# A change to a kernel

A Trainium2 kernel in raw Bass. Each change is traced through the code before it is run; then its result is given, and at the end why.

## The inputs

From the reference program:

~~~python
kernel_name = 'mk_gps_d2_gnn_r64_843e61'
~~~

The reference program's inputs, by name, type and shape:

~~~text
x: float32 [128, 768]
src: int32 [2048]
dst: int32 [2048]
L0_gnn_W1: float32 [768, 6144]
L0_gnn_a_src1: float32 [8, 768]
L0_gnn_a_dst1: float32 [8, 768]
L0_gnn_b1: float32 [6144]
L0_gnn_W2: float32 [6144, 768]
L0_gnn_a_src2: float32 [1, 768]
L0_gnn_a_dst2: float32 [1, 768]
L0_gnn_b2: float32 [768]
L0_mix_Wqkv: float32 [2304, 768]
L0_mix_Wp: float32 [768, 768]
L0_mix_bp: float32 [768]
L0_mix_w_q: float32 [12, 64]
L0_mix_w_k: float32 [12, 64]
L0_ffn_w_router: float32 [8, 768]
L0_ffn_expert_bias: float32 [8]
L0_ffn_Wg: float32 [8, 1536, 768]
L0_ffn_Wu: float32 [8, 1536, 768]
L0_ffn_Wd: float32 [8, 768, 1536]
L0_ffn_sg: float32 [1536, 768]
L0_ffn_su: float32 [1536, 768]
L0_ffn_sd: float32 [768, 1536]
L1_gnn_W1: float32 [768, 256]
L1_gnn_a_src1: float32 [4, 64]
L1_gnn_a_dst1: float32 [4, 64]
L1_gnn_b1: float32 [256]
L1_gnn_W2: float32 [256, 256]
L1_gnn_a_src2: float32 [1, 256]
L1_gnn_a_dst2: float32 [1, 256]
L1_gnn_b2: float32 [256]
L1_gnn_Wm1: float32 [256, 256]
L1_gnn_bm1: float32 [256]
L1_gnn_Wm2: float32 [256, 768]
L1_gnn_bm2: float32 [768]
L1_mix_w_qkv: float32 [768, 2304]
L1_mix_w_proj: float32 [768, 768]
L1_mix_b_proj: float32 [768]
L1_ffn_P: float32 [8, 768, 16]
L1_ffn_C: float32 [8, 64, 16]
L1_ffn_W1: float32 [8, 64, 16, 32]
L1_ffn_b1: float32 [8, 64, 32]
L1_ffn_W2: float32 [8, 64, 32, 16]
L1_ffn_b2: float32 [8, 64, 16]
L1_ffn_G1: float32 [128, 256]
L1_ffn_g1b: float32 [256]
L1_ffn_G2: float32 [256, 768]
L1_ffn_g2b: float32 [768]
~~~

## The kernel

This version passes the check below. Parts that the changes do not touch are left out, as marked.

~~~python
from contextlib import ExitStack
import concourse.bass as bass
from concourse import mybir
P = 128
N = 128
D = 768
KD = D // P
HALF = D // 2
SLOT = 3072
R = 6
S = 3
H0 = 8
# ... lines 13 to 26 left out
AX = mybir.AxisListType.X
# ... lines 28 to 38 left out
UNITS = 32
# ... lines 40 to 66 left out
def build(nc, x_d, src_d, dst_d, stream_d, small_d, wqb_d, wk_d, rows_d, ga_d, brow_d, wsm_d, w13_d, out_d):
    with ExitStack() as ctx:
        def sb(name, shape, dt=F32):
            return ctx.enter_context(nc.sbuf_tensor(name, shape, dt))
        def sem(name):
            return ctx.enter_context(nc.semaphore(name))
        ps = ctx.enter_context(nc.psum_tensor("ps", [P, 8, 512], F32))
# ... lines 74 to 82 left out
        ident = sb("ident", [P, P])
# ... lines 84 to 96 left out
        gz = sb("gz", [P, 1536])
# ... lines 98 to 114 left out
        edg = stat[:, 96:128]
        awt = sb("awt", [12, P])
        wkb = gz[:, 384:384 + D]
        zt1, ATs, dg = gz[:, 0:P], gz[:, P:2 * P], gz[:, 2 * P:3 * P]
        hsf = hsb[:].rearrange("p a n -> p (a n)")
        by_t = lambda t: t.bitcast(BF16).rearrange("p (t n) -> p t n", t=8)
        soh = [by_t(hsf[:, 0:512]), by_t(hsf[:, 512:1024])]
        doh = [by_t(hsf[:, 1024:1536]), by_t(yb[:, 0:512])]
        asb = [hsf[:, 0:FB], hsf[:, FB:2 * FB]]
        hhb = [gz[:, 0:FB], gz[:, FB:2 * FB]]
        L1Z, L1D, L1AT = gz[:, 0:512], gz[:, 512:1024], gz[:, 1024:1536]
        gT, gT2 = yb[:, 0:256], yb[:, 256:512]
        fT = yb[:, 512:768]
        xTf = hTs
        a_rows = ((hTs[:], gqm[:]), (pa[:, 0:D], wkb))
        oT5 = qkv[:, D:D + P]
        xT5 = gz[:, 1152:1152 + P]
        yT, k2 = hsb[:, 0, :], hsb[:, 1, :]
        wsm = qkv[:, 0:1024]
        zz, zTs = hsb[:, 1, 0:512], gqm[:, 256:384]
        scs, se, ww = ps[:, 4, :], gz[:, 512:1024], gz[:, 1024:1536]
        def part_of(c, a, n):
            return raw[:, c % R, a:a + n]
        PW, B2, CST = part_of(L1 + 6, FP, D), part_of(L1 + 6, FB2, P), part_of(L1 + 6, FCST, 1)
        CB, G1 = part_of(L1 + 7, FCC, 512), part_of(L1 + 7, FG1, 512)
        W2 = [part_of(L1 + 8, FW2[0], 1024), part_of(L1 + 11, FW2[1], 1024)]
        G2 = part_of(L1 + 11, FG2, 2 * D)
        w1 = [part_of(L1 + 6, 0, 2048), part_of(L1 + 7, 0, 2048), part_of(L1 + 8, 0, 2048), qkv[:, 0:2048]]
        hg = raw[:, (L1 + 9) % R:(L1 + 9) % R + 2, :].rearrange("p s c -> p (s c)")
        wcat, taken = part_of(L1 + 7, 0, 1024), part_of(L1 + 7, 1024, 512)
        whf = whi[:].rearrange("p s c -> p (s c)")
        w_ab = [whf[:, 2048 * p:2048 * (p + 1)] for p in range(4)]
        z_ab = whf[:, 8192:9216]
        wlf = wlo[:].rearrange("p s c -> p (s c)")
        expand, wTs = wlf[:, 0:2048], wlf[:, 2048:3072]
        tail_h, tail_l = (t[:].rearrange("p b n -> p (b n)")[:, 0:FB] for t in (xTh, xTl))
        wTf = eb[:, 0:512]
        sent_to = [part_of(L1 + 8, 512 * i, 512) for i in range(PLACES)]
# ... lines 153 to 158 stand in the diff
        used = sem("used")
        x_in = [sem("x_in_first"), sem("x_in_second")]
        first_in = {c: sem(f"first_in{c}") for c in HALVED}
        pieces_in = [sem("pieces_in0"), sem("pieces_in1")]
        xf_pro_ready = [sem("xf_pro_first"), sem("xf_pro_second")]
        xT5_ready = sem("xT5_ready")
        first_hi = sem("first_hi")
        first_lo = sem("first_lo")
        xf0_ready = sem("xf0_ready")
        cnt_ready = sem("cnt_ready")
        g_out = sem("g_out")
        al_ready = sem("al_ready")
        ffn_out = sem("ffn_out")
        tail_copied = sem("tail_copied")
        tail_ready = sem("tail_ready")
        edges_in = sem("edges_in")
        small_in = sem("small_in")
        wq_in = sem("wq_in")
        wk_in = sem("wk_in")
        brow_in = sem("brow_in")
        row_in = [sem("row_in_even"), sem("row_in_odd")]
        row_free = sem("row_free")
        ga_in = sem("ga_in")
        out_in = sem("out_in")
        pool_chain = sem("pool_chain")
        consts = sem("consts")
        dve_chain = sem("dve_chain")
        onehots = sem("onehots")
        count_out = sem("count_out")
        ln_var = sem("ln_var")
        ln_rstd = sem("ln_rstd")
        xn_ready = sem("xn_ready")
        xT_out = sem("xT_out")
        xTh_ready = sem("xTh_ready")
        xTl_ready = sem("xTl_ready")
        qkv_copied = sem("qkv_copied")
        mix_pe = sem("mix_pe")
        mix_dve = sem("mix_dve")
# ... lines 197 to 231 left out
        hTh_ready = sem("hTh_ready")
        hTl_ready = sem("hTl_ready")
        bias_out = sem("bias_out")
        bias_added = sem("bias_added")
        xf_ready = [sem("xf_first"), sem("xf_second")]
        gh_out = sem("gh_out")
        gh_copied = sem("gh_copied")
        wsm_in = sem("wsm_in")
        w13_in = sem("w13_in")
        block_out = sem("block_out")
        spread4_out = sem("spread4_out")
        AT4_out = sem("AT4_out")
        AT4_copied = sem("AT4_copied")
        agg4_out = sem("agg4_out")
        relu_ready = sem("relu_ready")
        g4_out = sem("g4_out")
        mlp_out = sem("mlp_out")
        squares = sem("squares")
        q_copied = sem("q_copied")
        q_squared = sem("q_squared")
        k_squared = sem("k_squared")
        norms_ready = sem("norms_ready")
        wy_ready = sem("wy_ready")
        y4_ready = sem("y4_ready")
        w1_rounded = sem("w1_rounded")
        w_ab_ready = sem("w_ab_ready")
        z_cleared = sem("z_cleared")
        fold_ready = sem("fold_ready")
        expand_ready = sem("expand_ready")
        zT_out = sem("zT_out")
        zT_copied = sem("zT_copied")
        z_out = sem("z_out")
        zh_ready = sem("zh_ready")
        zz_ready = sem("zz_ready")
        zz_out = sem("zz_out")
        z_ab_ready = sem("z_ab_ready")
        scores_out = sem("scores_out")
        top_ready = sem("top_ready")
        se_ready = sem("se_ready")
# ... lines 271 to 276 stand in the diff
        f_out = sem("f_out")
        f_gelu = sem("f_gelu")
        hid_out = sem("hid_out")
        gelu_done = sem("gelu_done")
        Y_out = sem("Y_out")
        spread_out = sem("spread_out")
        wTf_out = sem("wTf_out")
        wTf_copied = sem("wTf_copied")
        sent_in = [sem(f"sent_in{i}") for i in range(PLACES)]
        weighted = sem("weighted")
        def onehot_of(a):
            return (iota[:].unsqueeze(1).broadcast_to([P, 8, P]), edg[:, a:a + 8].unsqueeze(2).broadcast_to([P, 8, P]))
        def wait(eng, s, v):
            if not (isinstance(v, int) and v <= 0):
                eng.wait_ge(s, v)
        class Chain:
            def __init__(self, eng, s):
                self.eng, self.s, self.base, self.k = eng, s, 0, 0
            def link(self, ins):
                self.k += 1
                ins.then_inc(self.s, 1)
                self.eng.wait_ge(self.s, self.base + self.k)
        block = ctx.enter_context(nc.Block())
        @block.sync
        def _(sp):
            def load(c, k, land_extra=0):
                n = chunk_len(k)
                sp.dma_start(raw[:, k % R, 0:n], stream_d[c, :, 0:n] if isinstance(c, int)
                             else stream_d[bass.ds(c, 1), :, 0:n].rearrange("a p n -> (a p) n")).then_inc(landed[k % R], 16)
            def load_halves(c):
                a = SLOT // 2
                sp.dma_start(raw[:, c % R, 0:a], stream_d[c, :, 0:a]).then_inc(first_in[c], 16)
                sp.dma_start(raw[:, c % R, a:SLOT], stream_d[c, :, a:SLOT]).then_inc(landed[c % R], 16)
            for half in range(2):
                sp.dma_start(xres[:, half * HALF:(half + 1) * HALF], x_d[:, half * HALF:(half + 1) * HALF]).then_inc(x_in[half], 16)
            for i in range(3):
                sp.dma_start(raw[:, 0, i * PIECE:(i + 1) * PIECE], stream_d[0, :, i * PIECE:(i + 1) * PIECE]).then_inc(
                    pieces_in[i] if i < 2 else landed[0], 16)
                if i == 0:
# ... lines 316 to 387 left out
            for i, u in enumerate(SENT):
# ... lines 389 to 392 left out
                sp.dma_start(sent_to[i % PLACES], rows.unsqueeze(1).broadcast_to([4, 32, 512])).then_inc(sent_in[i % PLACES], 16)
# ... lines 394 to 398 left out
        def _(pool):
            ch = Chain(pool, pool_chain)
            ch.link(nc.gpsimd.memset(ident[:], 0.0))
            nc.gpsimd.affine_select(out=ident[:], in_=ident[:], compare_op=ALU.not_equal, fill=1.0, base=0,
# ... lines 403 to 423 left out
        def _(act):
# ... lines 425 to 432 left out
            def copy(out, in_, s):
                nc.scalar.activation(out, in_, ACT.Copy).then_inc(s, 1)
            def xT_hi(n):
                for half in range(2):
                    act.wait_ge(xT_out, 2 * n - 1 + half)
                    copy(xTh[:, 3 * half:3 * half + 3, :].rearrange("p b n -> p (b n)"), ps[:, 2 + half, 0:HALF], xTh_ready)
            def xT_first(n):
                act.wait_ge(xT_out, 2 * n - 1)
                copy(xTf[:, 0:HALF], ps[:, 2, 0:HALF], xf_ready[0])
            def x_copy(n, b0):
                for half in range(2):
                    act.wait_ge(stats_read, 2 * n - 3 + half)
                    copy(xres[:, half * HALF:(half + 1) * HALF], ps[:, b0 + half, 0:HALF], x_copied)
            def qkv_copy(i, bank):
                act.wait_ge(used, i + 1)
                n = 512 if i < 4 else 256
                copy(qkv[:, 512 * i:512 * i + n], ps[:, bank, 0:n], qkv_copied)
            def mix_softmax(n):
                act.wait_ge(mix_dve, n)
                nc.scalar.activation(awt[:], ps[0:12, 5, 128:256], ACT.Exp, bias=mst[0:12, 1:2], scale=0.125,
                                     accum_out=mst[0:12, 2:3]).then_inc(mix_act, 1)
            def h_copy(h, d, part, s, v):
# ... lines 455 to 457 left out
                copy(hsb[:, d, 512 * part:512 * part + n], ps[:, part, 0:n], h_copied)
            def soft_exp(n):
                act.wait_ge(score_ready, n)
                nc.scalar.activation(zt1, zt1, ACT.Exp, bias=nm[:, 0:1]).then_inc(exp_done, 1)
            def AT_copy(n):
                act.wait_ge(AT_out, n)
                copy(ATs, ps[:, 4, 128:256], AT_copied)
            def hT_copy(h):
                act.wait_ge(hT_out, h + 1)
                wait(act, al_out, h)
                copy(hTs[:, 0:512], ps[:, 7, :], hT_copied)
                copy(hTs[:, 512:768], ps[:, 4, 256:512], hT_copied)
            def elu_exp(n):
                wait(act, oTl_ready, n - 1)
                for bank in range(2):
                    act.wait_ge(agg_out if bank else agg_first, n)
                    for f, to in ((ACT.Exp, eb), (ACT.Relu, yb)):
# ... lines 475 to 489 left out
            def hi_half(c, half):
# ... lines 491 to 496 left out
                copy(whi[:, c % S, a], raw[:, c % R, a], hi_ready if half else first_hi)
# ... lines 498 to 501 left out
            copy(xTf[:, 0:HALF], ps[:, 2, 0:HALF], xf_pro_ready[0])
            for half in range(2):
                act.wait_ge(xf_pro_ready[half], 1)
                copy(xTh[:, 3 * half:3 * half + 3, :].rearrange("p b n -> p (b n)"), ps[:, 2 + half, 0:HALF], xTh_ready)
            act.wait_ge(landed[0], 16)
            copy(whi[:, 0, 2 * PIECE:SLOT], raw[:, 0, 2 * PIECE:SLOT], hi_ready)
            copy(xT5, xTf[:, 5 * P:D], xT5_ready)
# ... lines 509 to 522 left out
            copy(mixa, ps[:, 5, 256:268], mix_act)
# ... lines 524 to 531 left out
            copy(mixa, ps[:, 5, 256:268], mix_act)
# ... lines 533 to 537 left out
            copy(whi[:, 10 % S, halves2[1]], raw[:, 10 % R, halves2[1]], hi_ready)
# ... lines 539 to 561 left out
            copy(xTh[:].rearrange("p b n -> p (b n)")[:, 0:512], ps[:, 7, :], mix_act)
            copy(xTh[:].rearrange("p b n -> p (b n)")[:, 512:768], ps[:, 2, 0:256], mix_act)
# ... lines 564 to 582 left out
            copy(hsb[:, 0, 0:HALF], ps[:, 5, 0:HALF], g_copied)
            his(32)
            act.wait_ge(al_ready, 1)
            copy(hsb[:, 0, HALF:D], ps[:, 6, 0:HALF], g_copied)
# ... lines 587 to 591 left out
            copy(whi[:, 33 % S, halves2[1]], raw[:, 33 % R, halves2[1]], hi_ready)
            xT_hi(2)
            for half in range(2):
                act.wait_ge(xTl_ready, 3 + half)
                copy(xTf[:, half * HALF:(half + 1) * HALF], ps[:, 2 + half, 0:HALF], xf0_ready)
            his(34)
            act.wait_ge(rscore, 1)
            nc.scalar.activation(stat[:, 128:136], stat[:, 128:136], ACT.Exp, bias=nm[:, 0:1],
# ... lines 600 to 604 left out
            def hT_hi(j, free):
                act.wait_ge(T_out, j + 1)
                act.wait_ge(used, free)
                copy(oTh[:, 0:FB], ps[:, 4, :], hTh_ready)
# ... lines 609 to 626 left out
            copy(tail_h, ps[:, 4, :], tail_copied)
# ... lines 628 to 632 left out
            def q_square(bank, n, at, done):
                act.wait_ge(block_out, done)
                copy(yT[:, at:at + n], ps[:, bank, 0:n], q_copied)
# ... lines 636 to 639 left out
            def w1_round(p):
# ... lines 641 to 644 left out
                copy(w_ab[p], w1[p], w1_rounded)
            x_copy(3, 5)
            xT_first(3)
            act.wait_ge(gh_out, 1)
            copy(gqm[:, 0:256], ps[:, 5, 0:256], gh_copied)
            act.wait_ge(score_ready, 10)
            for h in range(4):
                nc.scalar.activation(L1Z[:, h * P:(h + 1) * P], L1Z[:, h * P:(h + 1) * P], ACT.Exp,
                                     bias=nm[:, h:h + 1]).then_inc(exp_done, 1)
            q_square(0, 512, 0, 4)
            q_square(1, 256, 512, 6)
            act.wait_ge(AT4_out, 1)
            copy(L1AT, ps[:, 6, :], AT4_copied)
            relu2(gT, 0, "gb1", agg4_out, 1)
            w1_round(0)
            act.wait_ge(g4_out, 1)
            copy(gqm[:, 256:512], ps[:, 5, 256:512], gh_copied)
            w1_round(1)
            act.wait_ge(score_ready, 11)
            nc.scalar.activation(L1Z[:, 0:P], L1Z[:, 0:P], ACT.Exp, bias=nm[:, 0:1]).then_inc(exp_done, 1)
            k_square(2, 512, 0, 10)
            act.wait_ge(AT4_out, 2)
            copy(L1AT[:, 0:P], ps[:, 6, 0:P], AT4_copied)
            k_square(3, 256, 512, 12)
            relu2(gT, 0, "gb2", agg4_out, 2)
            w1_round(2)
            relu2(gT2, 256, "bm1", mlp_out, 1)
            act.wait_ge(fold_ready, 1)
            copy(expand.rearrange("p (m h) -> p m h", h=32), fold.unsqueeze(2).broadcast_to([P, 64, 32]), expand_ready)
            w1_round(3)
            x_copy(4, 2)
            xT_first(4)
            act.wait_ge(z_out, 1)
            z3 = ps[:, 0, 0:P].rearrange("p (s r) -> p s r", r=16)
            zz4 = zz.rearrange("p (s q r) -> p s q r", s=8, q=4)
            for q in (0, 2):
                copy(zz4[:, :, q, :].bitcast(F32R), z3, zh_ready)
            act.wait_ge(zz_out, 1)
            act.wait_ge(z_cleared, 1)
            for half in range(2):
# ... lines 685 to 692 stand in the diff
                act.wait_ge(hid_out, u + 1)
# ... lines 694 to 711 stand in the diff
                                     bias=sm("fg1b")[:, b:b + 1]).then_inc(f_gelu, 1)
        @block.vector
        def _(dve):
            ch = Chain(dve, dve_chain)
            link = ch.link
            V = nc.vector
            def lo(c, k, n=None):
                n = n or split_len(k)
                dve.wait_ge(hi_ready, c + 1)
                V.tensor_tensor(wlo[:, k % S, 0:n], raw[:, k % R, 0:n], whi[:, k % S, 0:n].bitcast(F32),
                                ALU.subtract).then_inc(lo_ready, 1)
            def los(c):
                lo(c, c)
            def stats_half(half):
                return V.bn_stats(bst[:, 6 * half:6 * half + 6], xres[:, half * HALF:(half + 1) * HALF])
            def bank_stats(n, b0, s, v):
                for half in range(2):
                    dve.wait_ge(s, v + half)
                    V.bn_stats(bst[:, 6 * half:6 * half + 6], ps[:, b0 + half, 0:HALF]).then_inc(stats_read, 1)
                dve.wait_ge(stats_read, 2 * n - 2)
            def layernorm(n):
                link(V.bn_aggr(mv, bst))
                V.tensor_scalar(veps, mv[:, 1:2], EPS, None, ALU.add).then_inc(ln_var, 1)
                dve.wait_ge(ln_rstd, n)
                for half in range(2):
                    a = slice(half * HALF, (half + 1) * HALF)
                    wait(dve, x_copied, 2 * n - 3 + half if n > 1 else 0)
                    V.tensor_scalar(xn[:, a], xres[:, a], mv[:, 0:1], rstd, ALU.subtract, ALU.mult).then_inc(xn_ready, 1)
            def xT_lo(n):
                for half in range(2):
                    dve.wait_ge(xTh_ready, 2 * n - 1 + half)
                    b3 = slice(3 * half, 3 * half + 3)
                    V.tensor_tensor(xTl[:, b3, :].rearrange("p b n -> p (b n)"), ps[:, 2 + half, 0:HALF],
                                    xTh[:, b3, :].bitcast(F32).rearrange("p b n -> p (b n)"),
                                    ALU.subtract).then_inc(xTl_ready, 1)
            def xT_second(n):
                dve.wait_ge(xT_out, 2 * n)
                V.tensor_copy(xTf[:, HALF:D], ps[:, 3, 0:HALF]).then_inc(xf_ready[1], 1)
            def add_bias(n, b0):
                dve.wait_ge(bias_out, n)
                V.tensor_tensor(xres[:].rearrange("p (a n) -> p a n", a=2), ps[:, b0:b0 + 2, 0:HALF],
                                xres[:].rearrange("p (a n) -> p a n", a=2), ALU.add).then_inc(bias_added, 1)
# ... lines 754 to 758 left out
            def lo_part(c, half):
                dve.wait_ge(hi_ready, c + 1)
                a = slice(half * (SLOT // 2), (half + 1) * (SLOT // 2))
                return V.tensor_tensor(wlo[:, c % S, a], raw[:, c % R, a], whi[:, c % S, a].bitcast(F32), ALU.subtract)
            def lo_half(c, half):
# ... lines 764 to 768 left out
                V.tensor_tensor(wlo[:, c % S, a], raw[:, c % R, a], whi[:, c % S, a].bitcast(F32),
                                ALU.subtract).then_inc(lo_ready if half else first_lo, 1)
# ... lines 771 to 785 left out
            V.tensor_tensor(wlo[:, 0, 2 * PIECE:SLOT], raw[:, 0, 2 * PIECE:SLOT], whi[:, 0, 2 * PIECE:SLOT].bitcast(F32),
                            ALU.subtract).then_inc(lo_ready, 1)
# ... lines 788 to 794 left out
            def head_scores():
                V.tensor_reduce(mixa, xn[:].rearrange("p (h c) -> p h c", c=64), AX, ALU.add).then_inc(mix_dve, 1)
            halves = lambda t: t.rearrange("p (a n) -> p a n", a=2)
            def mix_max(n_pe):
                dve.wait_ge(mix_pe, n_pe)
                link(V.tensor_reduce(mst[0:12, 0:1], ps[0:12, 5, 128:256], AX, ALU.max))
                V.tensor_scalar(mst[0:12, 1:2], mst[0:12, 0:1], -0.125, None, ALU.mult).then_inc(mix_dve, 1)
            def mix_norm(n_act):
                dve.wait_ge(mix_act, n_act)
                link(V.reciprocal(mst[0:12, 3:4], mst[0:12, 2:3]))
                V.tensor_scalar(awt[:], awt[:], mst[0:12, 3:4], None, ALU.mult).then_inc(mix_dve, 1)
            by_head = lambda t: t.rearrange("p (h c) -> p h c", c=64)
            def mix_weigh(n_act, t):
                dve.wait_ge(mix_act, n_act)
                return V.tensor_tensor(by_head(xn[:]), by_head(t), mixa.unsqueeze(2).broadcast_to([P, 12, 64]), ALU.mult)
# ... lines 810 to 814 left out
            V.tensor_tensor(cnt[:], ps[:, 4, 0:P], ident[:], ALU.add).then_inc(cnt_ready, 1)
# ... lines 816 to 835 left out
            def alpha_diag(h):
# ... lines 837 to 839 left out
                V.tensor_scalar(dg, ident[:], al[:, 0:1], None, ALU.mult).then_inc(diag_ready, 1)
            def alpha_rows(h, d, landed_rows, last=False):
# ... lines 842 to 853 left out
                V.tensor_scalar(dg, ident[:], al[:, 0:1], None, ALU.mult).then_inc(diag_ready, 1)
            def scores(n, e_ap, z, ad):
                dve.wait_ge(E_out, n)
                link(V.scalar_tensor_tensor(z, e_ap, ad, cneg[:], ALU.add, ALU.add))
                link(V.scalar_tensor_tensor(z, z, 0.2, z, ALU.mult, ALU.max))
                V.tensor_reduce(nm[:, 0:1], z, AX, ALU.max, negate=True).then_inc(score_ready, 1)
            def weights(n, z):
                dve.wait_ge(exp_done, n)
                link(V.scalar_tensor_tensor(z, z, 1.0, cnt[:], ALU.mult, ALU.mult, accum_out=den[:, 0:1]))
                link(V.reciprocal(rcp[:, 0:1], den[:, 0:1]))
                V.tensor_scalar(z, z, rcp[:, 0:1], None, ALU.mult).then_inc(A_ready, 1)
            def elu(n):
                dve.wait_ge(y_ready, n)
                V.scalar_tensor_tensor(yb[:], eb[:], 1.0, yb[:], ALU.min, ALU.add).then_inc(elu_ready, 1)
            def o_lo(n, split=True):
                w = D if split else 5 * P
                dve.wait_ge(oTh_ready, n)
                V.scalar_tensor_tensor(oTl[:, 0:w], yb[:, 0:w], -1.0, oTh[:, 0:w].bitcast(F32), ALU.add,
                                       ALU.subtract).then_inc(oTl_ready, 1)
# ... lines 873 to 887 left out
            def step(h, c, d, k, rows, last=False, split=False):
# ... lines 889 to 896 left out
                else:
                    alpha_rows(h, d, rows, last=True)
                    elu(h)
                    V.tensor_tensor(xres[:], xres[:], qkv[:, 0:D], ALU.add).then_inc(x_summed, 1)
# ... lines 901 to 914 left out
            V.tensor_tensor(xTl[:].rearrange("p b n -> p (b n)")[:, 0:512], ps[:, 7, :],
                            xTh[:].rearrange("p b n -> p (b n)")[:, 0:512].bitcast(F32), ALU.subtract)
            V.tensor_tensor(xTl[:].rearrange("p b n -> p (b n)")[:, 512:768], ps[:, 2, 0:256],
                            xTh[:].rearrange("p b n -> p (b n)")[:, 512:768].bitcast(F32), ALU.subtract).then_inc(mix_dve, 1)
# ... lines 919 to 937 left out
            link(V.tensor_tensor(al[:, 0:2], al[:, 0:2], al[:, 2:4], ALU.add))
            V.tensor_scalar(dg, ident[:], al[:, 0:1], None, ALU.mult).then_inc(diag_ready, 1)
# ... lines 940 to 952 left out
            link(V.tensor_reduce(mx[:, 0:1], sc, AX, ALU.max))
# ... lines 954 to 956 left out
            def router_top():
                dve.wait_ge(rexp_done, 1)
                link(V.reciprocal(rcp[:, 0:1], den[:, 0:1]))
                link(V.tensor_scalar(sc, sc, rcp[:, 0:1], None, ALU.mult))
                link(V.tensor_tensor(sel, sc, sm("ebias"), ALU.add))
# ... lines 962 to 964 left out
            def router_weights():
                link(V.tensor_scalar(sel, iota[:, 0:8], v8[:, 0:1], None, ALU.is_equal))
                link(V.scalar_tensor_tensor(sel, iota[:, 0:8], v8[:, 1:2], sel, ALU.is_equal, ALU.add))
                link(V.tensor_tensor(sel, sel, sc, ALU.mult))
                link(V.tensor_reduce(den[:, 0:1], sel, AX, ALU.add))
                link(V.tensor_scalar(den[:, 0:1], den[:, 0:1], 1e-9, None, ALU.add))
                link(V.reciprocal(rcp[:, 0:1], den[:, 0:1]))
                link(V.tensor_scalar(comb[:, 3:27].rearrange("p (e t) -> p e t", t=3),
                                     sel.unsqueeze(2).broadcast_to([P, 8, 3]), rcp[:, 0:1], None, ALU.mult))
            def hT_lo(j):
                dve.wait_ge(hTh_ready, j + 1)
                V.tensor_tensor(oTl[:, 0:FB], ps[:, 4, :], oTh[:, 0:FB].bitcast(F32), ALU.subtract).then_inc(hTl_ready, 1)
# ... lines 977 to 1001 left out
            V.tensor_tensor(tail_l, ps[:, 4, :], tail_h.bitcast(F32), ALU.subtract).then_inc(tail_ready, 1)
# ... lines 1003 to 1007 left out
            to4 = lambda t: t.unsqueeze(2).broadcast_to([P, 4, P])
            dve.wait_ge(ga_in, 16)
            dve.wait_ge(gh_copied, 1)
            link(V.tensor_tensor(eb[:, 0:512].rearrange("p (a n) -> p a n", a=2),
                                 gqm[:, 0:256].unsqueeze(1).broadcast_to([P, 2, 256]),
                                 pa[:, 0:512].rearrange("p (a n) -> p a n", a=2), ALU.mult))
            link(V.tensor_reduce(al, eb[:, 0:512].rearrange("p (h c) -> p h c", c=64), AX, ALU.add))
            V.tensor_tensor(b4(L1D), ident[:].unsqueeze(1).broadcast_to([P, 4, P]), to4(al[:, 0:4]),
                            ALU.mult).then_inc(diag_ready, 1)
            V.tensor_tensor(fold, ident[:, 0:64], ident[:, 64:128], ALU.add).then_inc(fold_ready, 1)
            dve.wait_ge(spread4_out, 1)
            hd = lambda t, h: t[:, h * P:(h + 1) * P]
            for h in range(4):
                ins = V.scalar_tensor_tensor(hd(L1Z, h), ps[:, 6, h * P:(h + 1) * P], al[:, 4 + h:5 + h], cneg[:],
                                             ALU.add, ALU.add)
            link(ins)
            link(V.scalar_tensor_tensor(L1Z, L1Z, 0.2, L1Z, ALU.mult, ALU.max))
            V.tensor_reduce(nm, b4(L1Z), AX, ALU.max, negate=True).then_inc(score_ready, 1)
# ... lines 1026 to 1029 left out
            link(V.tensor_tensor(b4(L1Z), b4(L1Z), cnt[:].unsqueeze(1).broadcast_to([P, 4, P]), ALU.mult))
            link(V.tensor_reduce(den, b4(L1Z), AX, ALU.add))
            link(V.tensor_scalar(den, den, 1e-16, None, ALU.add))
            link(V.reciprocal(rcp, den))
            V.tensor_tensor(b4(L1Z), b4(L1Z), to4(rcp), ALU.mult).then_inc(A_ready, 1)
            def w1_split(p):
                dve.wait_ge(w1_rounded, p + 1)
                V.scalar_tensor_tensor(w_ab[p], w_ab[p].bitcast(F32), CST, w1[p], ALU.mult, ALU.add).then_inc(w_ab_ready, 1)
            dve.wait_ge(q_squared, 2)
            V.tensor_reduce(stat[:, 100:106], b6(xn[:]), AX, ALU.add).then_inc(squares, 1)
            V.tensor_reduce(sums[:, 0:6], b6(yT), AX, ALU.add)
# ... lines 1041 to 1044 left out
            V.tensor_scalar(hd(L1D, 0), ident[:], al[:, 0:1], None, ALU.mult).then_inc(diag_ready, 1)
            z = hd(L1Z, 0)
            dve.wait_ge(spread4_out, 2)
            link(V.scalar_tensor_tensor(z, ps[:, 6, 0:P], al[:, 1:2], cneg[:], ALU.add, ALU.add))
            link(V.scalar_tensor_tensor(z, z, 0.2, z, ALU.mult, ALU.max))
            V.tensor_reduce(nm[:, 0:1], z, AX, ALU.max, negate=True).then_inc(score_ready, 1)
            dve.wait_ge(exp_done, 14)
            link(V.scalar_tensor_tensor(z, z, 1.0, cnt[:], ALU.mult, ALU.mult, accum_out=den[:, 0:1]))
            link(V.tensor_scalar(den[:, 0:1], den[:, 0:1], 1e-16, None, ALU.add))
            link(V.reciprocal(rcp[:, 0:1], den[:, 0:1]))
            V.tensor_scalar(z, z, rcp[:, 0:1], None, ALU.mult).then_inc(A_ready, 1)
            dve.wait_ge(k_squared, 1)
            V.tensor_reduce(stat[:, 106:110], b4(k2[:, 0:512]), AX, ALU.add)
            V.tensor_reduce(sums[:, 6:10], b4(ps[:, 2, :]), AX, ALU.add)
            dve.wait_ge(k_squared, 2)
            V.tensor_reduce(stat[:, 110:112], b6(k2[:, 512:D]), AX, ALU.add).then_inc(squares, 1)
            link(V.tensor_reduce(sums[:, 10:12], b6(ps[:, 3, 0:256]), AX, ALU.add))
            w1_split(0)
            fct, both = stat[:, 136:142], stat[:, 142:148]
            link(V.tensor_tensor(fct, sums[:, 0:6], sums[:, 6:12], ALU.mult))
            dve.wait_ge(norms_ready, 2)
            link(V.tensor_tensor(both, rn[:, 0:6], rn[:, 6:12], ALU.mult))
            link(V.tensor_tensor(fct, fct, both, ALU.mult))
            link(V.tensor_scalar(fct, fct, float(N), None, ALU.add))
            link(V.reciprocal(fct, fct))
            link(V.tensor_tensor(both, both, rn[:, 6:12], ALU.mult))
            link(V.tensor_tensor(fct, fct, both, ALU.mult))
            for b in range(KD):
                ins = V.scalar_tensor_tensor(yT[:, b * P:(b + 1) * P], yT[:, b * P:(b + 1) * P],
                                             fct[:, b:b + 1], k2[:, b * P:(b + 1) * P], ALU.mult, ALU.mult)
            link(ins)
            V.memset(zz.rearrange("p (s q r) -> p s q r", s=8, q=4)[:, :, 3, 2:16], 0.0)
            V.memset(zz.rearrange("p (s q r) -> p s q r", s=8, q=4)[:, :, 3, 0:2], 1.0).then_inc(wy_ready, 1)
            dve.wait_ge(block_out, 16)
            V.tensor_tensor(yT[:, 0:512], ps[:, 4, :], yT[:, 0:512], ALU.mult).then_inc(y4_ready, 1)
            w1_split(1)
            w1_split(2)
            w1_split(3)
            dve.wait_ge(block_out, 18)
            V.tensor_tensor(yT[:, 512:D], ps[:, 1, 0:256], yT[:, 512:D], ALU.mult).then_inc(y4_ready, 1)
            bank_stats(4, 2, F_out, 3)
            layernorm(4)
            xT_second(4)
            add_bias(2, 6)
            dve.wait_ge(zT_out, 1)
            V.tensor_copy(zTs, ps[:, 5, 0:P]).then_inc(zT_copied, 1)
            zz4 = zz.rearrange("p (s q r) -> p s q r", s=8, q=4)
            dve.wait_ge(zh_ready, 2)
            V.tensor_tensor(zz4[:, :, 1, :], ps[:, 0, 0:P].rearrange("p (s r) -> p s r", r=16), zz4[:, :, 0, :],
                            ALU.subtract).then_inc(zz_ready, 1)
            dve.wait_ge(scores_out, 1)
            for s in range(8):
                ins = V.max(tv[:, 8 * s:8 * s + 8], scs[:, 64 * s:64 * s + 64])
# ... lines 1098 to 1105 stand in the diff
                for s in range(4 * g, 4 * g + 4):
                    ins = V.match_replace(out=taken[:, 64 * s:64 * s + 64], in_to_replace=tv[:, 8 * s:8 * s + 8],
# ... lines 1108 to 1127 stand in the diff
                    k = SENT.index(u)
                    dve.wait_ge(sent_in[k % PLACES], 16 * (k // PLACES) + 16)
                    made = sent_to[k % PLACES]
                else:
                    k = MADE.index(u)
                    dve.wait_ge(spread_out, k + 1)
# ... lines 1134 to 1141 stand in the diff
                V.tensor_tensor(xres[:, a], ps[:, 2 + half, 0:HALF], xres[:, a], ALU.add).then_inc(x_ready, 1)
        @block.tensor
        def _(pe):
            mm = nc.tensor.matmul
            def ready(c):
                pe.wait_ge(lo_ready, c + 1)
            def part3(out, sh, sl, wh, wl, first, last, shared=False):
                mm(out, sh, wh, start=first, stop=False, skip_group_check=shared)
                mm(out, sh, wl, start=False, stop=False, skip_group_check=shared)
                return mm(out, sl, wh, start=False, stop=last, skip_group_check=shared)
            def up(out, k, n, xh, xl, between=None):
                for t in range(KD):
                    if between and t == KD - 1:
                        between()
                    if k in NATIVE and t == KD - 1:
                        return mm(out, xT5, raw[:, k % R, t * n:(t + 1) * n], start=False, stop=True)
                    ins = part3(out, xh[:, t, :], xl[:, t, :], whi[:, k % S, t * n:(t + 1) * n],
                                wlo[:, k % S, t * n:(t + 1) * n], t == 0, t == KD - 1)
                return ins
            def down(banks, k, off, ts, sh, sl, first=False, last=False):
                for i, t in enumerate(ts):
                    for half in range(2):
                        a = off + i * D + half * HALF
                        ins = part3(ps[:, banks[half], 0:HALF], sh[:, t * P:(t + 1) * P], sl[:, t * P:(t + 1) * P],
                                    whi[:, k % S, a:a + HALF], wlo[:, k % S, a:a + HALF],
                                    first and i == 0, last and i == len(ts) - 1)
                return ins
            def transpose6(src, n):
                for half in range(2):
                    pe.wait_ge(xn_ready, 2 * n - 1 + half)
                    for b in range(3 * half, 3 * half + 3):
                        ins = nc.tensor.transpose(ps[:, 2 + half, (b % 3) * P:(b % 3 + 1) * P], src[:, b * P:(b + 1) * P], ident[:])
                    ins.then_inc(xT_out, 1)
            def first_up():
                out = ps[:, 0, :]
                at = lambda t: slice(512 * t, 512 * t + 512)
                for t in range(4):
                    if t % 2 == 0:
# ... lines 1180 to 1247 left out
            def to_rows(v):
                pe.wait_ge(mix_dve, v)
                nc.tensor.transpose(ps[0:12, 5, 128:256], mixa, ident[:]).then_inc(mix_pe, 1)
            def to_columns(v):
                pe.wait_ge(mix_dve, v)
                nc.tensor.transpose(ps[:, 5, 256:268], awt[:], ident[0:12, 0:12]).then_inc(mix_pe, 1)
# ... lines 1254 to 1261 left out
            def A_transpose(n):
                pe.wait_ge(A_ready, n)
                nc.tensor.transpose(ps[:, 4, P:2 * P], zt1, ident[:]).then_inc(AT_out, 1)
            def h_transpose(h, d):
                pe.wait_ge(h_copied, 2 * h + 2)
                wait(pe, hT_copied, 2 * h)
                for b in range(4):
                    nc.tensor.transpose(ps[:, 7, b * P:(b + 1) * P], hsb[:, d, b * P:(b + 1) * P], ident[:])
                wait(pe, AT_copied, h)
                for b in range(4, 6):
                    ins = nc.tensor.transpose(ps[:, 4, (b - 2) * P:(b - 1) * P], hsb[:, d, b * P:(b + 1) * P], ident[:])
# ... lines 1273 to 1288 left out
            def add_x(banks, half, first=False):
                mm(ps[:, banks[half], 0:HALF], ident[:], xres[:, half * HALF:(half + 1) * HALF], start=first, stop=False)
# ... lines 1291 to 1347 left out
            for b in range(6):
                out = ps[:, 7, b * P:(b + 1) * P] if b < 4 else ps[:, 2, (b - 4) * P:(b - 3) * P]
                ins = nc.tensor.transpose(out, qkv[:, 2 * D + b * P:2 * D + (b + 1) * P], ident[:])
# ... lines 1351 to 1407 left out
            def T(j, d):
                pe.wait_ge(hh_ready, j + 1)
                wait(pe, hTl_ready, j)
                for b in range(4):
                    ins = nc.tensor.transpose(ps[:, 4, b * P:(b + 1) * P], hhb[d][:, b * P:(b + 1) * P], ident[:])
# ... lines 1413 to 1480 left out
            for h in range(4):
                ins = nc.tensor.transpose(ps[:, 6, h * P:(h + 1) * P], L1Z[:, h * P:(h + 1) * P], ident[:])
# ... lines 1483 to 1502 left out
            nc.tensor.transpose(ps[:, 6, 0:P], L1Z[:, 0:P], ident[:]).then_inc(AT4_out, 1)
# ... lines 1504 to 1552 left out
                ins = mm(ps[:, 5, 0:P], PW[:, t * P:(t + 1) * P], xTf[:, t * P:(t + 1) * P], start=t == 0, stop=t == KD - 1)
            ins.then_inc(zT_out, 1)
            for t in range(KD):
                ins = mm(ps[:, 0, 0:P], xTf[:, t * P:(t + 1) * P], PW[:, t * P:(t + 1) * P], start=t == 0, stop=t == KD - 1)
            ins.then_inc(z_out, 1)
            pe.wait_ge(zT_copied, 1)
            mm(ps[:, 4, :], zTs, CB, start=True, stop=True).then_inc(scores_out, 1)
            pe.wait_ge(zz_ready, 1)
            for p in range(4):
                ins = nc.tensor.transpose(ps[:, 1, p * P:(p + 1) * P], zz[:, p * P:(p + 1) * P], ident[:])
            ins.then_inc(zz_out, 1)
            unit = lambda u: (2 * (u // 4) + u % 2, u % 4 // 2)
            def hidden(u):
                b, g = unit(u)
                for i in range(2):
                    p = 2 * g + i
                    ins = mm(ps[:, u % 4, 256 * i:256 * i + 256], w_ab[p][:, b * P:(b + 1) * P], z_ab[:, 256 * p:256 * p + 256],
                             start=True, stop=True)
                ins.then_inc(hid_out, 1)
            def spread_weights(u):
                k = MADE.index(u)
                if k >= 3:
                    pe.wait_ge(weighted, MADE[k - 3] + 1)
                b, g = unit(u)
                mm(ps[:, SPREAD[k % 3], :], expand[:, b * P:(b + 1) * P], wTs[:, 512 * g:512 * g + 512],
                   start=True, stop=True).then_inc(spread_out, 1)
            def project(u, last=False):
                b, g = unit(u)
                for s4 in range(4):
                    at = (16 * s4 + b) * 16
                    ins = mm(ps[32 * s4:32 * s4 + 16, 6, g * P:(g + 1) * P], W2[g][:, at:at + 16],
                             hg[:, 512 * (u % HELD) + s4 * P:512 * (u % HELD) + (s4 + 1) * P], start=False, stop=last,
                             skip_group_check=True)
                ins.then_inc(Y_out, 1)
            pe.wait_ge(z_ab_ready, 2)
            pe.wait_ge(w_ab_ready, 4)
            for u in range(4):
                hidden(u)
            pe.wait_ge(bias_added, 2)
# ... lines 1592 to 1598 stand in the diff
                for s in range(4):
                    at = 512 * g + s * P
                    ins = nc.tensor.transpose(ps[:, (5, 7)[g], s * P:(s + 1) * P], wcat[:, at:at + P], ident[:])
                ins.then_inc(wT_out, 1)
            pe.wait_ge(expand_ready, 1)
            pe.wait_ge(wT_copied[0], 1)
            spread_weights(0)
            for g in range(2):
                for s in range(4):
# ... lines 1608 to 1613 stand in the diff
            for s in range(8):
                mm(ps[32 * (s % 4):32 * (s % 4) + 16, 6, (s // 4) * P:(s // 4 + 1) * P], B2[:, 16 * s:16 * s + 16],
                   wTs[:, s * P:(s + 1) * P].bitcast(F32), start=False, stop=False, skip_group_check=True)
            pe.wait_ge(wTf_copied, 1)
            spread_weights(2)
            for u in range(0, UNITS, 2):
                pe.wait_ge(weighted, u + 2)
                for v in (u + 3, u + 4):
                    if v in MADE:
# ... lines 1623 to 1628 stand in the diff
                    hidden(u + AHEAD + 1)
            pe.wait_ge(c_copied, 1)
            for b in range(2):
                for g in range(2):
                    ins = mm(ps[:, 1 - b, 0:P], G1[:, 256 * g + b * P:256 * g + (b + 1) * P],
                             cT[:, g * P:(g + 1) * P], start=g == 0, stop=g == 1)
                ins.then_inc(f_out, 1)
            for t in range(2):
                pe.wait_ge(f_gelu, t + 1)
                for half in range(2):
                    ins = mm(ps[:, 2 + half, 0:HALF], fT[:, t * P:(t + 1) * P],
                             G2[:, D * t + half * HALF:D * t + (half + 1) * HALF], start=t == 0, stop=t == 1)
                    if t == 1:
                        ins.then_inc(F_out, 1)
def kernel(**inputs):
    import concourse.bacc as bacc
    import numpy as np
    from concourse.bass_utils import run_bass_kernel_spmd
    a = {k: np.asarray(v) for k, v in inputs.items()}
    def up(w, c0, n):
        return w[:, c0:c0 + n].reshape(KD, P, n).transpose(1, 0, 2).reshape(P, KD * n)
    def down(w, k0, n):
        return w[k0 * P:(k0 + n) * P].reshape(n, P, D).transpose(1, 0, 2).reshape(P, n * D)
    stream = np.zeros((NCH, P, SLOT), np.float32)
    def put(c, *parts):
        at = 0
        for p in parts:
            stream[c, :, at:at + p.shape[1]] = p
            at += p.shape[1]
        assert at == chunk_len(c)
    def put_qkv(cs, w):
        for i, c in enumerate(cs):
            put(c, up(w, 512 * i, 512 if i < 4 else 256))
    w1, w2 = a["L0_gnn_W1"], a["L0_gnn_W2"]
    put_qkv(range(5), a["L0_mix_Wqkv"].T)
    for h in range(2):
        put(5 + 2 * h, up(w1, D * h, 512))
        put(6 + 2 * h, up(w1, D * h + 512, 256))
# ... lines 1667 to 1691 left out
    small = np.concatenate([
# ... lines 1693 to 1695 left out
        np.broadcast_to(a["L0_ffn_expert_bias"], (P, 8)),
        part(a["L1_gnn_b1"], 2), part(a["L1_gnn_b2"], 2), part(a["L1_gnn_bm1"], 2), part(a["L1_ffn_g1b"], 2)], 1)
    rows = lambda v, n=P: np.broadcast_to(v.reshape(1, -1), (n, v.size))
# ... lines 1699 to 1708 left out
    ww = np.zeros((4, 2, 4, 16, 2048), np.float32)
    for s in range(8):
        cc[s, :, s] = a["L1_ffn_C"][s].T
        bb[:, :, s] = a["L1_ffn_b2"][s]
        ww[s // 2, s % 2, 0:3] = a["L1_ffn_W1"][s].transpose(1, 0, 2).reshape(16, 2048)
        ww[s // 2, s % 2, 3, 0:2] = a["L1_ffn_b1"][s].reshape(2048)
    ww = ww.reshape(4, P, 2048)
# ... lines 1716 to 1719 left out
    put(L1 + 6, ww[0], pz, bb.reshape(P, P), cst.reshape(P, 1))
    put(L1 + 7, ww[1], cc.reshape(P, 512), g1.reshape(P, 512))
    put(L1 + 8, ww[2], w2x[0])
# ... lines 1723 to 1725 left out
    arrays = {
        "x_in_d": a["x"], "src_d": a["src"].reshape(P, 16), "dst_d": a["dst"].reshape(P, 16), "stream_d": stream,
        "small_d": small, "wqb_d": rows(a["L0_mix_w_q"]), "wk_d": rows(a["L0_mix_w_k"]), "rows_d": a_rows, "ga_d": ga,
        "brow_d": brow, "wsm_d": wsm, "w13_d": ww[3],
# ... lines 1730 to 1736 left out
~~~

## The check

Each version is built for the chip and then run in the instruction-level simulator with its race detector on. The run must end, and the outputs must be finite and agree with the reference within bounds. A version can fail by a data race, a semaphore race, a deadlock, NaN or inf, wrong values, a read of memory that it has not written, or a refusal by the build. The simulator fills memory that was never written with NaN and refuses most reads of bytes that still belong to an earlier tile.

## Change 1, to the kernel above

~~~diff
--- before.py
+++ after.py
@@ -153,6 +153,7 @@
         cT, fold = eb[:, 0:256], eb[:, 512:576]
         tv, tden = gqm[:, 0:64], gqm[:, 64:72]
         t4 = gqm[:, 128:160]
+        rden, rdenT = gz[:, 0:256], gz[:, 256:512]
         landed = [sem(f"landed{i}") for i in range(R)]
         hi_ready = sem("hi_ready")
         lo_ready = sem("lo_ready")
@@ -271,6 +272,9 @@
         top_exp = sem("top_exp")
         se_exp = sem("se_exp")
         wcat_ready = sem("wcat_ready")
+        rden_ready = sem("rden_ready")
+        rdenT_out = sem("rdenT_out")
+        rdenT_copied = sem("rdenT_copied")
         wT_out = sem("wT_out")
         wT_copied = [sem("wT_first"), sem("wT_second")]
         c_copied = sem("c_copied")
@@ -685,8 +689,6 @@
                 r = slice(64 * half, 64 * half + 64)
                 copy(z_ab[r, :].rearrange("p (a j n) -> p a j n", a=4, j=2)[:, :, half, :],
                      ps[r, 1, :].rearrange("p (a n) -> p a n", a=4), z_ab_ready)
-            act.wait_ge(top_ready, 1)
-            nc.scalar.activation(t4, t4, ACT.Exp).then_inc(top_exp, 1)
             act.wait_ge(se_ready, 1)
             nc.scalar.activation(se, se, ACT.Exp).then_inc(se_exp, 1)
             def gelu(u, d):
@@ -694,18 +696,21 @@
                 wait(act, Y_out, u - HELD + 1)
                 at = 512 * (u % HELD)
                 nc.scalar.activation(hg[:, at:at + 512], ps[:, d, :], ACT.Gelu_apprx_tanh).then_inc(gelu_done, 1)
-            for d in range(3):
-                gelu(d, d)
+            gelu(0, 0)
             act.wait_ge(wT_out, 1)
             copy(wTs[:, 0:512], ps[:, 5, :], wT_copied[0])
+            gelu(1, 1)
+            gelu(2, 2)
+            act.wait_ge(top_ready, 1)
+            nc.scalar.activation(t4, t4, ACT.Exp).then_inc(top_exp, 1)
             for u in range(3, 6):
                 gelu(u, u % 4)
             act.wait_ge(wTf_out, 1)
             copy(wTf, ps[:, 4, :], wTf_copied)
             for u in range(6, UNITS):
                 gelu(u, u % 4)
-            act.wait_ge(Y_out, UNITS)
-            copy(cT, ps[:, 6, 0:256], c_copied)
+            act.wait_ge(rdenT_out, 1)
+            copy(rdenT, ps[:, 0, 0:256], rdenT_copied)
             for b in range(2):
                 act.wait_ge(f_out, b + 1)
                 nc.scalar.activation(fT[:, b * P:(b + 1) * P], ps[:, 1 - b, 0:P], ACT.Gelu_apprx_tanh,
@@ -1098,8 +1103,6 @@
             link(ins)
             v3 = tv.rearrange("p (s k) -> p s k", k=8)
             by_s = lambda t: t.rearrange("p (s m) -> p s m", m=64)
-            V.tensor_tensor(t4.rearrange("p (s k) -> p s k", k=4), v3[:, :, 0:4], v3[:, :, 0:1].broadcast_to([P, 8, 4]),
-                            ALU.subtract).then_inc(top_ready, 1)
             V.tensor_tensor(by_s(se), by_s(scs), v3[:, :, 0:1].broadcast_to([P, 8, 64]), ALU.subtract).then_inc(se_ready, 1)
             link(V.memset(v3[:, :, 4:8], 3e38))
             for g in range(2):
@@ -1108,20 +1111,13 @@
                                           in_values=scs[:, 64 * s:64 * s + 64], imm_value=-3e38)
                 link(ins)
                 if g == 0:
-                    dve.wait_ge(top_exp, 1)
-                    link(V.tensor_reduce(tden, t4.rearrange("p (s k) -> p s k", k=4), AX, ALU.add))
-                    link(V.reciprocal(tden, tden))
                     dve.wait_ge(se_exp, 1)
                 gs = slice(256 * g, 256 * g + 256)
                 link(V.scalar_tensor_tensor(ww[:, gs], taken[:, gs], -3e38, se[:, gs], ALU.is_equal, ALU.mult))
-                link(V.tensor_tensor(by_s(ww[:, gs]), by_s(ww[:, gs]),
-                                     tden[:, 4 * g:4 * g + 4].unsqueeze(2).broadcast_to([P, 4, 64]), ALU.mult))
                 w4 = wcat[:, 512 * g:512 * g + 512].rearrange("p (s a m) -> p s a m", s=4, a=2)
                 w3 = by_s(ww[:, gs])
                 link(V.tensor_copy(w4[:, :, 0, :].bitcast(F32R), w3))
                 V.tensor_tensor(w4[:, :, 1, :], w3, w4[:, :, 0, :], ALU.subtract).then_inc(wcat_ready, 1)
-            dve.wait_ge(wT_out, 2)
-            V.tensor_copy(wTs[:, 512:1024], ps[:, 7, :]).then_inc(wT_copied[1], 1)
             def weigh_hidden(u, d):
                 dve.wait_ge(gelu_done, u + 1)
                 if u in SENT:
@@ -1134,8 +1130,21 @@
                     made = ps[:, SPREAD[k % 3], :]
                 b = hg[:, 512 * (u % HELD):512 * (u % HELD) + 512]
                 V.tensor_tensor(b, b, made, ALU.mult).then_inc(weighted, 1)
-            for u in range(UNITS):
+            V.tensor_tensor(t4.rearrange("p (s k) -> p s k", k=4), v3[:, :, 0:4], v3[:, :, 0:1].broadcast_to([P, 8, 4]),
+                            ALU.subtract).then_inc(top_ready, 1)
+            weigh_hidden(0, 0)
+            dve.wait_ge(wT_out, 2)
+            V.tensor_copy(wTs[:, 512:1024], ps[:, 7, :]).then_inc(wT_copied[1], 1)
+            for u in range(1, UNITS):
                 weigh_hidden(u, u % 4)
+                if u == 4:
+                    dve.wait_ge(top_exp, 1)
+                    link(V.tensor_reduce(tden, t4.rearrange("p (s k) -> p s k", k=4), AX, ALU.add))
+                    V.reciprocal(rden.rearrange("p (s r) -> p s r", r=32),
+                                 tden.unsqueeze(2).broadcast_to([P, 8, 32])).then_inc(rden_ready, 1)
+            dve.wait_ge(rdenT_copied, 1)
+            dve.wait_ge(Y_out, UNITS)
+            V.tensor_tensor(cT, ps[:, 6, 0:256], rdenT, ALU.mult).then_inc(c_copied, 1)
             for half in range(2):
                 dve.wait_ge(F_out, 5 + half)
                 a = slice(half * HALF, (half + 1) * HALF)
@@ -1592,7 +1601,7 @@
             mm(ps[:, 6, 0:256], brow[96:97, 0:P], brow[96:97, 0:256], start=True, stop=False, skip_group_check=True)
             keep_busy(8, 7)
             for g in range(2):
-                for u in (4 + 2 * g, 5 + 2 * g):
+                for u in ((4,), (5, 6))[g]:
                     pe.wait_ge(gelu_done, u - 3)
                     hidden(u)
                 pe.wait_ge(wcat_ready, 1 + g)
@@ -1608,6 +1617,8 @@
                     at = 256 * g + 64 * s
                     ins = mm(ps[64 * g:64 * g + 64, 4, s * P:(s + 1) * P], ww[:, at:at + 64], ident[:], start=True, stop=True)
             ins.then_inc(wTf_out, 1)
+            pe.wait_ge(gelu_done, 4)
+            hidden(7)
             pe.wait_ge(wT_copied[1], 1)
             spread_weights(1)
             there(L1 + 11)
@@ -1623,6 +1634,12 @@
                         spread_weights(v)
                 for v in (u, u + 1):
                     project(v, last=v >= UNITS - 4)
+                if u == UNITS - 6:
+                    pe.wait_ge(rden_ready, 1)
+                    pe.wait_ge(gelu_done, UNITS - 3)
+                    for g in range(2):
+                        ins = mm(ps[:, 0, g * P:(g + 1) * P], rden[:, g * P:(g + 1) * P], ident[:], start=True, stop=True)
+                    ins.then_inc(rdenT_out, 1)
                 if u + AHEAD < UNITS:
                     pe.wait_ge(gelu_done, u + AHEAD - 2)
                     hidden(u + AHEAD)
~~~

### Trace

1. The hunks, in order.
 - Views `rden = gz[:, 0:256]` and `rdenT = gz[:, 256:512]` are added.
 - Semaphores `rden_ready`, `rdenT_out` and `rdenT_copied` are added.
 - ACT: the `t4` exp leaves the place before the `se` exp.
 - ACT: the order becomes gelu 0, `wTs` copy from bank 5, gelu 1, gelu 2, `t4` exp, gelu 3 to 5. At the end, `cT` copy becomes a `rdenT` copy from bank 0.
 - DVE: the `t4` subtract is removed from before `se_ready`. The `tden` reduce and reciprocal and the multiply of `ww` by `tden` are also removed. The copy of bank 7 moves.
 - DVE: `t4` is made before `weigh_hidden(0, 0)`, the bank 7 copy follows it, `rden` is made after unit 4, and `cT` is a product of bank 6 and `rdenT`.
 - PE: hidden units before the transposes become (4) and (5, 6).
 - PE: `hidden(7)` follows `wTf_out`.
 - PE: at u = 26, two matmuls write bank 0, columns 0 to 255.

2. Algebra. Is deferring 1/den legal? Weights enter bank 6 through `project` (hidden times spread weight) and through the B2 matmuls on `wTs`; both are linear. The SENT units use `sent_to` rows, whose source lines are left out. The candidates printed are `wTf` (from `ww`) and `wTs` (from `wcat`), and both now lack the factor. The bank starts from `brow[96:97, 0:P]` times `brow[96:97, 0:256]`, an outer product of one row with itself. That fits only as a zero fill, though its contents are left out. A nonzero fill would now be scaled.

3. Indexing of `rden`. The column is 32*s + r, s = 0..7, so column block g holds s = 4g + s4 at 32*s4 + r. The matmul with `rden[:, g*P:(g+1)*P]` stationary and `ident` moving gives out[32*s4 + r, n] = 1/den[n, 4g+s4]. `project` writes partitions `32 * s4:32 * s4 + 16`, columns `g * P:(g + 1) * P`, with `wTs[:, 512 * g:...]` holding s = 4g+s4 at s4*P. B2 uses `32 * (s % 4)` and `(s // 4) * P`. The layouts agree. Rows 16 to 31 of each quadrant hold the start fill times a finite reciprocal, so no NaN arises.

4. Is `t4` still right after `V.memset(v3[:, :, 4:8], 3e38)`? The subtract reads `v3[:, :, 0:4]` and `v3[:, :, 0:1]` only, and match_replace only reads `tv`. The largest `t4` is 0, so den lies between 1 and 4. `t4` is gqm 128:160, `tden` 64:72, `zTs` 256:384: disjoint. DVE increments `top_ready`, ACT waits and exps in place, DVE waits `top_exp` 1 before the reduce. The reduce is linked before the reciprocal reads `tden`, which matters since the Trainium skill's VectorE page says that the drain does not make a same-engine read-after-write safe. Closed by the `link`.

5. `se` path. `se_ready` still precedes the memset and reads only element 0 of each group. `se_exp` is awaited in g = 0 before `ww`. With the multiply gone, `ww` is linked and then read by `tensor_copy`, which is linked before the lo subtraction. Values are at most 1. Nothing else depended on the removed `top_exp` wait, as the moved one guards the only later read of `t4`.

6. Deadlock, first part. PE: hidden 0..3 (hid_out 4), bank 6 start, keep_busy. u = 4 waits gelu_done 1; ACT gives it with gelu 0 after se_exp, with no PE wait beyond hid_out 1. PE then waits wcat_ready 1, which DVE gives after se_exp. wT_out = 1 releases the ACT copy, gelu 1 and gelu 2. PE hidden 5 waits 2, hidden 6 waits 3; both come before ACT's `top_ready` wait. wcat_ready 2 gives wT_out 2. `top_ready` comes from DVE after wcat_ready 2 with no PE wait. No cycle.

7. Second part. DVE `weigh_hidden(0, 0)` waits gelu_done 1 and spread_out 1 (0 is in MADE, since PE calls `spread_weights(0)`). That spread needs `expand_ready` and `wT_copied[0]`, both from ACT and already passed. It does not need `wT_copied[1]`, which DVE now gives only afterwards. Then PE writes `wTf` in bank 4, and waits gelu_done 4 for hidden 7. ACT reaches gelu 3 after the `t4` exp with hid_out 4. DVE copies bank 7 after wT_out 2, and PE's `spread_weights(1)` waits `wT_copied[1]`. ACT gelu 4 and 5 need hid_out 5 and 6, wTf_out is already given without hidden 7, and gelu 7 needs hid_out 8, from `hidden(7)`. Closed.

8. Bank reuse. Hidden 5 (bank 1) follows gelu_done 2, hidden 6 (bank 2) follows 3, hidden 7 (bank 3) follows 4: each waits for the gelu of u - 4. Could a spread overwrite bank 7 before the delayed DVE copy? Values of SPREAD are left out. The first spread waits only for the bank 5 copy both before and after, the second for the bank 7 copy, the third for the bank 4 copy. The old version already had the bank 7 copy unordered with spread 0, so 7 cannot be SPREAD[0] in a version without races. Bank 4 is rewritten by `wTf` after wcat_ready 2, behind all DVE reads of `scs`; the moved `t4` subtract reads `v3`, not bank 4.

9. Middle of the loop. AHEAD is left out, but eight units stand issued before the loop and `hidden(u + AHEAD)` must continue them, so AHEAD is 8. u = 22 issues 30 and 31; u = 24 issues none. DVE at u == 4 waits `top_exp`, which ACT gave before gelu 3, already needed by then. `rden_ready` = 1 long before PE's u = 26.

10. PE at u = 26, bank 0. The last hidden unit in bank 0 is 28. `pe.wait_ge(gelu_done, UNITS - 3)` is 29, so gelu 28 has completed its read; ScalarE is strict FIFO. Gelu 28 needs hid_out 29, issued at u = 20, and Y_out at 29 - HELD, below the 28 projects already issued. No cycle. No later hidden unit lands in bank 0. The second `start=True` clears bits and not data, as the Trainium skill's PSUM page states, and neither product accumulates; the open bank 6 group has another bank. Both operands are fp32 in SBUF.

11. Bank 0 afterwards. ACT copies after gelu 31 on rdenT_out 1, DVE waits `rdenT_copied` 1 and then gives `c_copied`, and PE's `f_out` matmuls write bank 1 then bank 0 only after `c_copied`. Ordered.

12. Owners of gz 0:512. `L1Z`, `zt1`, `ATs`, `dg`, `hhb` and part of `wkb` live there. The last printed reader is the PE transpose of `L1Z[:, 0:P]`, which gives AT4_out before y4, layer norm 4 and the z matmuls. DVE's `rden` write comes behind `wT_out` 2, later in PE order. `rdenT` by ACT follows rdenT_out. `se` begins at 512 and `ww` at 1024. The body of keep_busy is left out, but its call before the transposes is ordered likewise.

13. `cT` is eb 0:256, over `wTf` in eb 0:512. Could DMA or another reader still use it? DVE waits `Y_out` UNITS; every project follows `weighted`, which follows `sent_in`. DVE's write is thus after every send. The product reads one PSUM operand, bank 6, and one SBUF operand, both fp32, which is legal. The broadcast reciprocal writes 256 fp32 elements to SBUF.

14. Semaphores: each new one has one increment and single waits at 1. Against 256, the printed and omitted declaration lines amount to well under 200, so three more fit. `c_copied` now has a single DVE increment.

15. Weighing. The riskiest new access is the bank 0 write at u = 26, closed by `pe.wait_ge(gelu_done, UNITS - 3)`; next is the delayed bank 7 copy, closed by `wT_copied[1]`. Only the unseen brow row and omitted lines leave doubt. The forecast is a pass.

Verdict before the run: it passes the check (chance of passing: 90 in 100).

### Result

The version passed the check.

## Why change 1 passed

A near version deadlocked:

~~~text
DeadlockException: Deadlock detected!
simulate(): machine quiescent with 47 timeline(s) still parked — deadlock:
  core 0 I-1779: parked on SemWait { wait: SyncWait { sync_type: semaphore, id: 244, ant_name: Some("spread_out"), wait_mode: sem_ge_imm, wait_value: Some(1), wait_reg: None }, receive_overhead_ns: 7 }
  core 0 I-317: parked on SemWait { wait: SyncWait { sync_type: semaphore, id: 246, ant_name: Some("wTf_copied"), wait_mode: sem_ge_imm, wait_value: Some(1), wait_reg: None }, receive_overhead_ns: 0 }
[cut]
~~~

From that version to this one:

~~~diff
--- before.py
+++ after.py
@@ -710,4 +710,6 @@
             for u in range(6, UNITS):
                 gelu(u, u % 4)
+            act.wait_ge(rdenT_out, 1)
+            copy(rdenT, ps[:, 0, 0:256], rdenT_copied)
             for b in range(2):
                 act.wait_ge(f_out, b + 1)
@@ -1600,5 +1602,5 @@
             keep_busy(8, 7)
             for g in range(2):
-                for u in (4 + 2 * g, 5 + 2 * g):
+                for u in ((4,), (5, 6))[g]:
                     pe.wait_ge(gelu_done, u - 3)
                     hidden(u)
@@ -1616,4 +1618,6 @@
                     ins = mm(ps[64 * g:64 * g + 64, 4, s * P:(s + 1) * P], ww[:, at:at + 64], ident[:], start=True, stop=True)
             ins.then_inc(wTf_out, 1)
+            pe.wait_ge(gelu_done, 4)
+            hidden(7)
             pe.wait_ge(wT_copied[1], 1)
             spread_weights(1)
~~~

The change could most easily have broken in the handshake between PE and ACT around the first transposes. ACT now runs `gelu(0, 0)`, then `act.wait_ge(wT_out, 1)`, and only later `gelu(1, 1)`. PE must therefore reach the g = 0 transposes with `gelu_done` at 1. The line `for u in ((4,), (5, 6))[g]:` ensures this, because only `hidden(4)` stands before them and it waits for 1.

In the near version `(4 + 2 * g, 5 + 2 * g)` put `hidden(5)` there, with a wait for `gelu_done` 2. ACT gives 2 only after `wT_out` 1, and PE gives `wT_out` 1 only after that wait. This cycle follows from the code. The message fits it: a wait on `spread_out` 1 is DVE's in `weigh_hidden(0, 0)`, and PE's `spread_weights(0)` lies behind the stuck transposes. The wait on `wTf_copied` 1 is likely in left-out lines. The message does not name the stuck PE and ACT pair in its printed part.

The kernel before the change had the same PE loop, but ACT ran `for d in range(3)` of gelu before waiting for `wT_out`.

The near version also lacked ACT's `rdenT_copied` increment, so DVE's wait on `rdenT_copied` would have hung later (not run). Here `copy(rdenT, ps[:, 0, 0:256], rdenT_copied)` supplies it.

On a chip. No chip run of this version is shown, and a pass in the simulator leaves that open.

The trace in hindsight. The forecast was right. Step 6 decided it, by walking `gelu_done` 1, `wT_out` 1 and `gelu_done` 2 in order; step 7 carried the walk through `hidden(7)`, and step 11 found the `rdenT` copy.

Step 14 has a weak inference: "well under 200, so three more fit". The near version's message gives `wTf_copied` id 246, with the `sent_in` group and `weighted` declared after it, so the count of declarations does not show the room against 256. The build's acceptance settles that they fit.

Steps 2, 8 and 9 rested on left-out lines: the `brow` contents, `SPREAD`, and `AHEAD` inferred as 8. The pass settles values and races for the simulator only.

To carry over. When a wait is moved ahead of some gelu steps on ACT, recount how many `gelu_done` increments PE demands before it gives the semaphore that ACT awaits, and check that every new semaphore has its increment.
